# A change to a kernel

A Trainium2 kernel in raw Bass. Each change is traced through the code before it is run; then its result is given, and at the end why.

## The inputs

From the reference program:

~~~python
kernel_name = 'mk_gnn_resnorm_d4_gnn_r32_c984d5'
~~~

The reference program's inputs, by name, type and shape:

~~~text
x: float32 [3125, 32]
src: int32 [100000]
dst: int32 [100000]
edge_type_86: int32 [100000]
L0_gnn_weight: float32 [16, 32, 32]
L0_gnn_w_comp: float32 [86, 16]
L0_gnn_self_loop_weight: float32 [32, 32]
L0_gnn_A1_w: float32 [32, 32]
L0_gnn_A1_b: float32 [32]
L0_gnn_A2_w: float32 [32, 32]
L0_gnn_A2_b: float32 [32]
L0_gnn_rel_emb: float32 [86, 32]
L2_gnn_attn_w: float32 [64]
~~~

## The kernel

This version passes the check below. Parts that the changes do not touch are left out, as marked.

~~~python
from contextlib import ExitStack
from math import sqrt
import concourse.bass as bass
from concourse import mybir
F32, I32 = mybir.dt.float32, mybir.dt.int32
I8, BF16, F16, FP8, U8 = mybir.dt.int8, mybir.dt.bfloat16, mybir.dt.float16, mybir.dt.float8e4, mybir.dt.uint8
ALU, ACT, AX = mybir.AluOpType, mybir.ActivationFunctionType, mybir.AxisListType
P = 128
NODES, FEAT = 3125, 32
BLOCKS = -(-NODES // P)
NODES_PAD = BLOCKS * P
EDGES = 100000
TILES = -(-EDGES // P)
RELS, BASES = 86, 16
ROW = 64
BANK = 512
CHUNKS = [(c, min(BANK, NODES - c)) for c in range(0, NODES, BANK)]
# ... lines 18 to 22 left out
EDGE_COLS = 4
EDGES_PAD = TILES * P
SLOTS = 4
GROUPS = -(-TILES // SLOTS)
WINDOW = SLOTS * P
GROUPED = GROUPS * WINDOW
PAGE = 20
STARTS = (0, 1, 5, 9)
WIDTH = 11
HOTS = WIDTH + 1
PAIR_DSTS = (8, WIDTH, WIDTH, HOTS)
PAIRS = PAGE * BLOCKS
LINE = 7
LINES = GROUPS // LINE
BATCH = 4
BATCHES = GROUPS // BATCH
AHEAD = 21
SIDES = 14
# ... lines 41 to 43 left out
STORE_DELAY = SIDES + 10
LINE_AHEAD = 4
# ... lines 46 to 51 stand in the diff
REL_COLS = SCORED + BASES
SIDE = RELS + PAGE
PROJ = 2 * FEAT + SCORED
PROJ_AT, PROJ_PER_BANK = 100, 5
assert LINES * LINE == GROUPS == BATCHES * BATCH and PAIRS <= BANK and LINE_ROWS * LINE_GROUPS == GROUPS
# ... lines 57 to 60 left out
SET = 4
SETS = -(-BLOCKS // SET)
SUM_AT = 72
SOFT = FEAT + 1
# ... lines 65 to 79 left out
class Chain:
    def __init__(self, eng, sem):
        self.eng, self.sem, self.count, self.loops = eng, sem, 0, []
    def value(self):
        total = self.count
        for var, per_turn, _, _ in self.loops:
            total = var * per_turn + total
        return total
    def link(self, instruction):
        self.step(instruction)
        self.wait()
# ... lines 91 to 97 left out
    def leave(self):
        _, per_turn, turns, start = self.loops.pop()
        assert self.count - start == per_turn, (self.count - start, per_turn)
        self.count = start + turns * per_turn
class Carver:
    def __init__(self, whole, words):
        self.whole, self.words, self.at = whole, words, 0
    def cut(self, cols, dt=F32, n=P, n0=0):
        size = {F32: 4, I32: 4, BF16: 2, F16: 2, FP8: 1, U8: 1}[dt]
        words = -(-cols * size // 4)
        ap = self.whole[n0:n0 + n, self.at:self.at + words]
# ... lines 109 to 115 stand in the diff
        def sb(name, shape, dt=F32):
            return ctx.enter_context(nc.sbuf_tensor(name, shape, dt))
        def sem(name):
            return ctx.enter_context(nc.semaphore(name))
        feat_table = nc.dram_tensor("feat_table", [NODES_PAD, ROW], F32, kind="Internal").ap()
        dst_table = nc.dram_tensor("dst_table", [NODES_PAD, FEAT], F32, kind="Internal").ap()
# ... lines 122 to 127 stand in the diff
        dst_rows = sb("dst_rows", [P, BLOCKS, FEAT])
        agg = sb("agg", [P, BLOCKS, FEAT + 1])
        work = sb("work", [P, BLOCKS, FEAT])
# ... lines 131 to 137 stand in the diff
        rel_emb_t = sb("rel_emb_t", [FEAT, RELS])
        wc = sb("wc", [BASES, RELS])
        wb = sb("wb", [BASES, FEAT * FEAT])
        sl = sb("sl", [FEAT, FEAT])
# ... lines 142 to 144 left out
        ident = sb("ident", [P, P])
        ones = sb("ones", [P, P])
        eps = sb("eps", [P, 1])
        spare = sb("spare", [P, 1])
# ... lines 149 to 154 stand in the diff
        ADJ_WORDS = -(-BLOCKS * ADJ_COLS // 4)
        adj_words = sb("adj_words", [P, ADJ_WORDS])
# ... lines 157 to 163 left out
        last_edge = old.cut(BLOCKS * EDGE_COLS, I32).rearrange("p (b c) -> p b c", b=BLOCKS)
        rel_rows = old.cut(REL_ROW, n=RELS)
        last_no, last_src = old.cut(BLOCKS, I32), old.cut(BLOCKS, I32)
        zeros = old.cut(BANK)
# ... lines 168 to 174 stand in the diff
        base_t = stay.cut(GROUPS + 1, I32)
        row_f, pair_of, dst_off, last_off_1 = [stay.cut(GROUPS * SLOTS).rearrange("p (g k) -> p g k", k=SLOTS)
# ... lines 177 to 182 stand in the diff
        dst_t, next_t = [prep.cut(GROUPS * SLOTS, I32).rearrange("p (g k) -> p g k", k=SLOTS) for _ in range(2)]
        block_of = prep.cut(GROUPS * SLOTS, I32).rearrange("p (g k) -> p g k", k=SLOTS)
        bad_words = prep.cut(GROUPS * SLOTS)
        bad = bad_words.rearrange("p (g k) -> p g k", k=SLOTS)
        row_of = bad_words.bitcast(I32).rearrange("p (g k) -> p g k", k=SLOTS)
        carried = prep.cut(GROUPS)
# ... lines 189 to 198 stand in the diff
        score, weight_e = [sweep.cut(2 * SLOTS).rearrange("p (h k) -> p h k", h=2) for _ in range(2)]
        dst_hot = sweep.cut(2 * LINE * SLOTS * HOTS, BF16).rearrange("p (h g k d) -> p h g k d", h=2, g=LINE, k=SLOTS)
        weighted = sweep.cut(SLOTS * HOTS).rearrange("p (k d) -> p k d", k=SLOTS)
# ... lines 202 to 204 left out
        mixed = sweep.cut(2 * SLOTS * HOTS * MIXES).rearrange("p (h k d m) -> p h k d m", h=2, k=SLOTS, d=HOTS)
# ... lines 206 to 208 left out
        pages = page_fp8.rearrange("p (u b d) -> p u b d", u=PAGES, d=PAGE)
        page_bytes = page_fp8.bitcast(U8).rearrange("p (u b d) -> p u b d", u=PAGES, d=PAGE)
# ... lines 211 to 217 stand in the diff
        restart = dense.cut(BLOCKS * FEAT).rearrange("p (b f) -> p b f", b=BLOCKS)
        keep, unscale, last_keep = dense.cut(BLOCKS), dense.cut(BLOCKS), dense.cut(BLOCKS)
# ... lines 220 to 242 left out
        ps = ctx.enter_context(nc.psum_tensor("ps", [P, 8 * BANK], F32))
        def ps_block(b, cols, n=P, first_bank=0):
            at = first_bank * BANK + b * ROW
            return ps[0:n, at:at + cols]
        def ps_blocks(cols, b0, b1, n=P):
# ... lines 248 to 262 left out
        inputs_loaded = sem("inputs_loaded")
# ... lines 264 to 269 left out
        projected = sem("projected")
        lines_made, lines_stored = sem("lines_made"), sem("lines_stored")
        q_made = sem("q_made")
        parts_split, parts_stored = sem("parts_split"), sem("parts_stored")
        rows_made, rows_stored = sem("rows_made"), sem("rows_stored")
        bad_counted, bad_summed = sem("bad_counted"), sem("bad_summed")
        flag_ready = sem("flag_ready")
        gathered = [sem(f"gathered_{u}") for u in range(AHEAD)]
# ... lines 278 to 283 stand in the diff
        squared, counts_copied = sem("squared"), sem("counts_copied")
        score_ready, weight_ready = sem("score_ready"), sem("weight_ready")
        mixed_ready, mixed_used, sumsT_copied = sem("mixed_ready"), sem("mixed_used"), sem("sumsT_copied")
# ... lines 287 to 320 left out
        lastT_out, lastT_ready, current_out = sem("lastT_out"), sem("lastT_ready"), sem("current_out")
        root_in, root_out = sem("root_in"), sem("root_out")
# ... lines 323 to 329 stand in the diff
        TABLES = {P_REL: 2, P_SUM: 3, P_MAX: 5, P_SOFT: 6, P_OUTDEG: 6, P_PROP: 7}
        def either(eng, if_sorted, if_counted, otherwise):
# ... lines 332 to 341 left out
        def _(sp):
            sp.dma_start(src_t, src_cols).then_inc(src_loaded, 16)
            for to, of in ((dst_t, dst_cols.rearrange("p (g k) -> p g k", k=SLOTS)),
                           (next_t, next_cols.rearrange("p (g k) -> p g k", k=SLOTS)), (base_t, bases),
                           (dst_line, dst_rows_in), (rel_line, rel_rows_in)):
                sp.dma_start(to, of).then_inc(edges_loaded, 16)
# ... lines 348 to 352 left out
            for q in range(0, P, FEAT):
                loads.append((mix[q:q + FEAT, 0:BASES, :], weight.rearrange("m (i o) -> i m o", i=FEAT)))
                loads.append((mix[q:q + FEAT, BASES, :], self_loop))
            assert len(loads) == LOADS
            for dst, src in loads:
# ... lines 358 to 370 stand in the diff
                    sp.wait_ge(moved_copied, c + 1)
                    if g >= 1:
                        sp.wait_ge(rows_paged, 16 * g)
                    sp.dma_start(agg_table[bass.ds(base, PAGE), :], agg_rows[n * PAGE:(n + 1) * PAGE, c % ROW_PAGES, :])\
                      .then_inc(rows_paged, 16)
                for g in range(GROUPS):
                    if g % LINE == 0:
# ... lines 378 to 390 stand in the diff
                    if g >= STORE_DELAY:
                        store_rows(g - STORE_DELAY)
                for g in range(GROUPS - STORE_DELAY, GROUPS):
                    store_rows(g)
                sp.wait_ge(rows_paged, 16 * GROUPS)
                sp.dma_start(agg[:, 0:BLOCKS - 1, 0:FEAT], agg_table[0:(BLOCKS - 1) * P, :].rearrange("(b p) f -> p b f", p=P))\
                  .then_inc(agg_loaded, 16)
                last = rows_of(BLOCKS - 1)
                sp.dma_start(agg[0:last, BLOCKS - 1, 0:FEAT], agg_table[(BLOCKS - 1) * P:NODES, :]).then_inc(agg_loaded, 16)
            def run_dense():
                by_block = out.rearrange("(b p) f -> p b f", p=P)
                for nth, (b0, b1) in enumerate(((0, EARLY), (EARLY, BLOCKS))):
                    sp.wait_ge(result_ready, nth + 1)
# ... lines 404 to 409 stand in the diff
                def load_tiles(base):
                    with sp.Fori(0, TILES) as t:
                        sp.wait_ge(tile_done, t + (base + 1))
                        sp.dma_start(edge[:], edges[bass.ds(t * P, P), :]).then_inc(edge_in, 16)
                for p in range(P_PROP):
                    sp.wait_ge(table_ready[p], 1)
                    if p in (P_SUM, P_MAX):
                        sp.dma_start(table, rows[:]).then_inc(table_stored, 16)
# ... lines 418 to 422 left out
                with sp.Fori(0, STEPS) as s:
                    sp.wait_ge(table_ready[P_PROP], s + 1)
                    sp.dma_start(table, rows[:]).then_inc(table_stored, 16)
# ... lines 426 to 431 left out
        def _(pool):
            def numbers(to, pattern, base, step):
                pool.iota(to, pattern=pattern, base=base, channel_multiplier=step,
                          allow_small_or_imprecise_dtypes=True).then_inc(constants_made, 1)
            numbers(pair_no[:], [[1, HOTS * BLOCKS]], 0, 0)
# ... lines 437 to 442 stand in the diff
                               pattern=[[-1, P]], channel_multiplier=1).then_inc(constants_made, 1)
            def gather(to, table, index, done):
# ... lines 445 to 447 left out
            def gather_group(g):
                for t in range(g * SLOTS, min((g + 1) * SLOTS, TILES)):
# ... lines 450 to 460 stand in the diff
                    .then_inc(range_out, 1)
            def run_general():
                pool.wait_ge(rows_stored, 16)
# ... lines 464 to 497 left out
        def _(pe):
            pe.wait_ge(inputs_loaded, 16 * LOADS)
            pe.wait_ge(constants_made, CONSTANTS)
            for b in range(BLOCKS):
                mm = nc.tensor.matmul(ps[0:FEAT, b * P:(b + 1) * P], x[:, b, :], ident[:], start=True, stop=True)
                if b % 4 == 3 or b == BLOCKS - 1:
                    mm.then_inc(xT_out, 1)
# ... lines 505 to 509 left out
            for b in range(BLOCKS):
# ... lines 511 to 514 left out
                if b % PROJ_PER_BANK == PROJ_PER_BANK - 1:
                    mm.then_inc(projected, 1)
# ... lines 517 to 519 left out
            def run_sweep():
                pe.wait_ge(sweep_cleared, 1)
                def fetch(g):
# ... lines 523 to 527 left out
                    for k in range(SLOTS):
                        at = FETCHED + g % 2 * BANK + k * REL_COLS
                        e = g % LINE * WINDOW + k * P
                        for j in range(3):
                            mm = nc.tensor.matmul(ps[:, at:at + REL_COLS], lines[:, c % 2, e:e + P], side[:, g % SIDES, j, :],
                                                  start=(j == 0), stop=(j == 2))
                    mm.then_inc(fetched, 1)
                def count(g):
                    pe.wait_ge(pairs_ready, g + 1)
                    pe.wait_ge(row_hot_ready, g + 1)
                    at, h = COUNTS + g % 2 * BANK, g % 2
                    counted_to = 1 if g else 0
                    for k in range(SLOTS):
                        first, end = STARTS[k], STARTS[k] + min(PAIR_DSTS[k], WIDTH)
                        for d0, d1 in ((first, counted_to), (counted_to, end)):
                            if d1 > d0:
                                mm = nc.tensor.matmul(ps[:, at + d0 * BLOCKS:at + d1 * BLOCKS], row_hot[:, h, k, :],
# ... lines 545 to 547 left out
                    if g + 1 < GROUPS:
# ... lines 549 to 551 left out
                        mm = nc.tensor.matmul(ps[:, to:to + BLOCKS], row_hot[:, h, SLOTS - 1, :],
                                              pair_hot[:, h, SLOTS - 1, WIDTH * BLOCKS:HOTS * BLOCKS], start=True, stop=False)
                    mm.then_inc(pairs_used, 1)
                def sum_mixed(g):
                    pe.wait_ge(mixed_ready, g + 1)
                    at, h, u = MIXED + g % 2 * BANK, g % 2, g % AHEAD
                    for q in range(SLOTS):
                        first = STARTS[q] * MIXES
                        mm = nc.tensor.matmul(ps[q * FEAT:(q + 1) * FEAT, at + first:at + first + WIDTH * MIXES],
                                              xp[:, u, q, 0:FEAT], mixed[:, h, q, 0:WIDTH, :].rearrange("p d m -> p (d m)"),
                                              start=True, stop=True, tile_position=(0, q * FEAT))
                    if g + 1 < GROUPS:
# ... lines 564 to 566 left out
                        mm = nc.tensor.matmul(ps[q * FEAT:(q + 1) * FEAT, to:to + MIXES], xp[:, u, q, 0:FEAT],
                                              mixed[:, h, q, WIDTH, :], start=True, stop=True, tile_position=(0, q * FEAT))
                    mm.then_inc(mixed_used, 1)
                def times_bases(c):
                    pe.wait_ge(sumsT_copied, (c + 1) * BATCH)
                    pe.wait_ge(moved_copied, c)
                    for m in range(MIXES):
# ... lines 574 to 579 stand in the diff
                fetch(0)
                count(0)
                for g in range(GROUPS):
# ... lines 583 to 588 stand in the diff
                times_bases(BATCHES - 1)
                pe.wait_ge(flags_counted, 1)
                nc.tensor.matmul(ps[:, SMALL:SMALL + 1], ones[:], flag_parts[:, 0:1], start=True, stop=True)\
                  .then_inc(flags_summed, 1)
            def run_dense():
                def first_propagation():
                    last_block = BLOCKS - 1
                    def first_products(j, first, last):
                        for b in range(first, last):
                            mm = nc.tensor.matmul(ps[:, first_at(j):first_at(j) + 2 * FEAT], adj[:, b, j * P:(j + 1) * P],
# ... lines 599 to 606 left out
                    for n in range(SETS):
                        for j in range(*set_blocks(n)):
                            mm = first_products(j, second, BLOCKS)
                        mm.then_inc(set_summed, 1)
                def neighbour_sum(before, half, cols):
                    parts_before = before if before == 0 else before - SETS + len(halves)
                    for n in range(SETS):
                        blocks = range(n * SET, min((n + 1) * SET, BLOCKS))
# ... lines 615 to 617 left out
                        for first, last in spans:
                            for j in blocks:
                                at = sum_at(n, j % SET)
                                for b in range(first, last):
                                    if n == 0 and j == 0 and b % SET == 0:
                                        pe.wait_ge(parts_ready, parts_before + (b // SET + 1))
                                    mm = nc.tensor.matmul(ps[:, at:at + cols], adj[:, b, j * P:(j + 1) * P],
                                                          parts[:, half, b, 0:cols],
                                                          start=(b == 0), stop=(b == BLOCKS - 1))
                        mm.then_inc(set_summed, 1)
                neighbour_sum(0, 1, PARTS)
                pe.wait_ge(s_dst_ready, 1)
                for b in range(BLOCKS):
                    mm = nc.tensor.matmul(ps[:, b * P:(b + 1) * P], s_dst[:, b:b + 1].to_broadcast([P, P]), ident[:],
                                          start=True, stop=True)
                    if b % 4 == 3 or b == BLOCKS - 1:
                        mm.then_inc(score_row_out, 1)
# ... lines 635 to 638 left out
                def all_sums(b):
# ... lines 640 to 643 left out
                    if b == BLOCKS - 1:
                        mm.then_inc(all_summed, 1)
# ... lines 646 to 651 left out
                for b in range(BLOCKS):
# ... lines 653 to 660 left out
                    mm.then_inc(above_used, 1)
# ... lines 662 to 666 left out
            def run_general():
# ... lines 668 to 670 left out
                mm.then_inc(relations_out, 1)
                pe.sem_inc(tile_done, 1)
                def edge_sums(p, tile):
# ... lines 674 to 676 left out
                    with pe.Fori(0, TILES) as t:
# ... lines 678 to 681 left out
                        mm.then_inc(tile_done, 1)
                    for c, w in CHUNKS:
                        mm = nc.tensor.matmul(ps[0:cols, c:c + w], zeros[:, 0:cols], zeros[:, 0:w], start=False, stop=True)
                    mm.then_inc(sums_out, 1)
                def to_nodes(p, nth):
# ... lines 687 to 691 left out
                    mm.then_inc(nodes_out, 1)
                def top_to_nodes(nth):
# ... lines 694 to 698 left out
                    mm.then_inc(top_out, 1)
                for p in range(P_PROP):
# ... lines 701 to 704 left out
                    if p == P_REL:
# ... lines 706 to 711 left out
                        mm.then_inc(lastT_out, 1)
# ... lines 713 to 716 left out
                        mm.then_inc(current_out, 1)
# ... lines 718 to 725 left out
        def _(act):
            a = nc.scalar
            act.wait_ge(inputs_loaded, 16 * LOADS)
            act.wait_ge(small_out, 1)
            a.copy(a12[:, 2 * FEAT:PROJ], ps[0:SCORED, SMALL:SMALL + SCORED])
            a.copy(rel_side[:, 0:SCORED], ps[0:RELS, SMALL + 64:SMALL + 64 + SCORED]).then_inc(small_copied, 1)
# ... lines 732 to 736 left out
            for n in range(BLOCKS // PROJ_PER_BANK):
                act.wait_ge(projected, n + 1)
                last = a.copy(q_whole[:, n * PROJ_PER_BANK:(n + 1) * PROJ_PER_BANK, :], proj_blocks(n, 2 * FEAT, PROJ))
            last.then_inc(q_made, 1)
# ... lines 741 to 744 left out
            last.then_inc(rows_made, 1)
            def run_sweep():
                act.wait_ge(sweep_cleared, 1)
                def make_rows(g):
# ... lines 749 to 753 left out
                    last.then_inc(row_distances, 1)
# ... lines 755 to 767 left out
                def copy_sums(g):
                    act.wait_ge(mixed_used, g + 1)
# ... lines 770 to 773 left out
                    a.copy(sumsT[:, c % 2, n * PAGE:(n + 1) * PAGE, :].rearrange("p d m -> p (d m)"),
                           ps[:, at:at + PAGE * MIXES]).then_inc(sumsT_copied, 1)
                def copy_moved(c):
# ... lines 777 to 779 left out
                    a.copy(agg_rows[:, c % ROW_PAGES, :], ps[0:BATCH * PAGE, MOVED:MOVED + FEAT]).then_inc(moved_copied, 1)
# ... lines 781 to 806 left out
            def run_dense():
# ... lines 808 to 823 left out
                def copy_score_row(first, last):
                    for c in range(first, last):
                        at, w = CHUNKS[c]
                        act.wait_ge(score_row_out, c + 1)
                        a.copy(score_row[:, at:at + w], ps[:, at:at + w]).then_inc(score_row_copied, 1)
# ... lines 829 to 860 left out
            def run_general():
# ... lines 862 to 869 left out
                with act.Fori(0, TILES) as t:
                    act.wait_ge(score_out, t + (TILES + 1))
# ... lines 872 to 883 left out
        def _(dve):
# ... lines 885 to 898 left out
            def split(link, whole, rest, to):
                link(v.tensor_copy(to[0], whole))
                link(v.tensor_tensor(rest, whole, to[0], ALU.subtract))
                link(v.tensor_copy(to[1], rest))
                link(v.tensor_tensor(to[2], rest, to[1], ALU.subtract))
# ... lines 904 to 951 left out
            link(v.scalar_tensor_tensor(out=pair_of, in0=dst_off, scalar=float(BLOCKS), in1=block_of,
                                        op0=ALU.mult, op1=ALU.add))
            link(v.tensor_tensor(last_off_1, dst_t, next_t, ALU.not_equal))
            link(v.scalar_tensor_tensor(out=last_off_1, in0=dst_off, scalar=1.0, in1=last_off_1, op0=ALU.add, op1=ALU.mult))
# ... lines 956 to 961 stand in the diff
            dve.wait_ge(inputs_loaded, 16 * LOADS)
            split(link, rel_side[:], rel_rest, [rel_parts[:, j, :] for j in range(3)])
            link(v.tensor_copy(side[0:RELS], rel_parts.unsqueeze(1).to_broadcast([RELS, SIDES, 3, REL_COLS])))
# ... lines 965 to 973 left out
            link(v.tensor_copy(flags[0:1, 0:1], wide[:, 0:1]))
# ... lines 975 to 988 stand in the diff
                dve.sem_inc(sweep_cleared, 1)
                def make_line(g):
                    c = g // LINE
                    if g % LINE == 0:
                        dve.wait_ge(line_in[c % 2], 32 * (c // 2 + 1))
                    own = lines[:, c % 2, g % LINE * WINDOW:(g % LINE + 1) * WINDOW]
                    v.tensor_scalar(own, own, side_no[0:SIDE, 1:2], None, ALU.is_equal).then_inc(lines_ready, 1)
# ... lines 996 to 1002 stand in the diff
                    h = g % 2
                    if g >= 2:
                        dve.wait_ge(pairs_used, g - 1)
                    for k in range(SLOTS):
# ... lines 1007 to 1009 left out
                        last = v.tensor_scalar(pair_hot[:, h, k, 0:n], pair_no[:, 0:n], pair_of[:, g, k:k + 1], None,
                                               ALU.is_equal)
                    last.then_inc(pairs_ready, 1)
                def fetched_of(g):
                    at = FETCHED + g % 2 * BANK
# ... lines 1015 to 1023 stand in the diff
                    own_hot = dst_hot[:, g // LINE % 2, g % LINE]
# ... lines 1025 to 1031 stand in the diff
                                                .to_broadcast([P, SLOTS, HOTS]), scalar=0.0, in1=own_hot,
                                                op0=ALU.max, op1=ALU.mult))
                    n = [P, SLOTS, HOTS, BASES]
# ... lines 1035 to 1040 stand in the diff
                make_pairs(0)
                for g in range(GROUPS):
                    score_edges(g)
                    if g + 1 < GROUPS:
                        make_pairs(g + 1)
                    if g + LINE_AHEAD < GROUPS:
# ... lines 1047 to 1052 stand in the diff
                link(v.tensor_scalar(flag_parts[:, 0:1], flag_parts[:, 1:2], float(ADJ_MAX ** 2), None, ALU.is_gt))
                dve.sem_inc(flags_counted, 1)
# ... lines 1055 to 1057 left out
            def run_dense():
# ... lines 1059 to 1081 left out
                def summed(n, cols):
                    b0, b1 = set_blocks(n)
                    to_next = BANK if n == 0 else SUM_AT
                    blocks = ps[:, sum_at(n, 0):sum_at(n, 0) + SET * to_next].rearrange("p (k c) -> p k c", c=to_next)
# ... lines 1086 to 1153 left out
                for b in range(BLOCKS):
                    if b >= MASKS:
                        dve.wait_ge(above_used, b - MASKS + 1)
                    if b in BY_SCALAR:
                        n = BY_SCALAR.index(b)
                        dve.wait_ge(scalar_masks, n + 1)
                        v.scalar_tensor_tensor(out=above_words[:, b % MASKS, 0:words], in0=mask_words[:, 2 + n % 2, 0:words],
                                               scalar=all_but_lowest, in1=adj_ints[:, b, 0:words],
                                               op0=ALU.bitwise_and, op1=ALU.bitwise_and).then_inc(above_ready, 1)
                    else:
# ... lines 1164 to 1168 left out
                        v.tensor_tensor(above_words[:, b % MASKS, 0:words], mask_words[:, n % 2, 0:words],
                                        adj_ints[:, b, 0:words], ALU.bitwise_and).then_inc(above_ready, 1)
# ... lines 1171 to 1252 left out
            def run_general():
# ... lines 1254 to 1376 left out
                with dve.Fori(0, TILES) as t:
# ... lines 1378 to 1383 left out
                    dve.wait_ge(weight_out, t + (TILES + 1))
# ... lines 1385 to 1438 left out
def kernel(**inputs):
# ... lines 1440 to 1443 left out
    x_pad = np.zeros((NODES_PAD, FEAT), x.dtype)
    x_pad[:NODES] = x
    edges = np.zeros((EDGES_PAD, EDGE_COLS), np.int32)
# ... lines 1447 to 1449 left out
    grouped = np.zeros((GROUPED, 3), np.int32)
    grouped[:, 0:2] = NOWHERE
    grouped[:EDGES] = edges[:EDGES, 0:3]
    after = np.full((GROUPED,), NOWHERE, np.int32)
    after[:-1] = grouped[1:, 1]
    bases = np.full((P, GROUPS + 1), NOWHERE, np.int32)
    bases[:, :GROUPS] = grouped[::WINDOW, 1]
    def columns(of):
        return of.reshape(-1, P).T
    def with_bias(w, b):
# ... lines 1460 to 1466 stand in the diff
        "weight": np.asarray(inputs["L0_gnn_weight"]).reshape(BASES, FEAT * FEAT),
        "w_comp": np.asarray(inputs["L0_gnn_w_comp"]),
# ... lines 1469 to 1479 left out
    gnn(nc, out=out, **aps)
    r = run_bass_kernel_spmd(nc, [arrays], core_ids=[0])
    return r.results[0]["out"][:NODES]
~~~

## The check

Each version is built for the chip and then run in the instruction-level simulator with its race detector on. The run must end, and the outputs must be finite and agree with the reference within bounds. A version can fail by a data race, a semaphore race, a deadlock, NaN or inf, wrong values, a read of memory that it has not written, or a refusal by the build. The simulator fills memory that was never written with NaN and refuses most reads of bytes that still belong to an earlier tile.

## Change 1, to the kernel above

~~~diff
--- before.py
+++ after.py
@@ -46,6 +46,13 @@
 LINE_ROWS = 98
 LINE_GROUPS = GROUPS // LINE_ROWS
 NOWHERE = NODES_PAD - 1
+PICK_AT, PICKS = LINE + 3, LINES - 1
+PICKED = range(PICK_AT, PICK_AT + PICKS * LINE, LINE)
+PICK_WIDE = 4
+PICK_DEEP = -(-BLOCKS // PICK_WIDE)
+FIRST_STORED = 5
+FIRST_SIDES = FIRST_STORED * P // PAGE - 1
+HOTS_AT = ((1, range(0, 4)), (2, range(4, PICK_DEEP)))
 ROWS_BY_SCALAR = 1
 MIXES = BASES + 1
 SCORED = FEAT + 1
@@ -109,7 +116,7 @@
         self.at += words
         assert self.at <= self.words, (self.at, self.words)
         return (ap if dt == F32 else ap.bitcast(dt))[:, 0:cols]
-def gnn(nc, x_pad, edges, src_cols, dst_cols, next_cols, bases, dst_rows_in, rel_rows_in, a1_rows, a2_rows, rel_emb_cols,
+def gnn(nc, x_pad, edges, src_cols, pick_rows, dst_cols, next_cols, bases, dst_rows_in, rel_rows_in, a1_rows, a2_rows, rel_emb_cols,
          weight, w_comp, w_comp_t, self_loop, a1_t, a2_t, rel_emb, attn_w, out):
     ctx = ExitStack()
     with ctx:
@@ -122,6 +129,7 @@
         dst_parts = nc.dram_tensor("dst_parts", [NODES_PAD, 3 * REL_COLS], BF16, kind="Internal").ap()
         agg_table = nc.dram_tensor("agg_table", [NODES_PAD, FEAT], F32, kind="Internal").ap()
         line_table = nc.dram_tensor("line_table", [2, GROUPED], BF16, kind="Internal").ap()
+        pick_table = nc.dram_tensor("pick_table", [PICKS, WINDOW], F16, kind="Internal").ap()
         rel_table = nc.dram_tensor("rel_table", [RELS, REL_ROW], F32, kind="Internal").ap()
         x = sb("x", [P, BLOCKS, FEAT])
         rows = sb("rows", [P, BLOCKS, ROW])
@@ -131,7 +139,7 @@
         stat = sb("stat", [P, 4, BLOCKS])
         src_norm = sb("src_norm", [P, BLOCKS])
         dst_norm = sb("dst_norm", [P, BLOCKS])
-        aggT = sb("aggT", [FEAT + 1, NODES_PAD])
+        aggT = sb("aggT", [P, NODES_PAD])
         a12 = sb("a12", [FEAT + 1, PROJ])
         a1_n = sb("a1_n", [FEAT, SCORED])
         a2_n = sb("a2_n", [FEAT, SCORED])
@@ -149,6 +157,8 @@
         pair_no = sb("pair_no", [P, HOTS * BLOCKS], F16)
         row_no = sb("row_no", [P, P], BF16)
         hot_no = sb("hot_no", [P, HOTS], BF16)
+        next_no = sb("next_no", [P, HOTS], BF16)
+        pick_no = sb("pick_no", [P, PICK_DEEP])
         side_no = sb("side_no", [P, 2])
         flags = sb("flags", [1, 2], I32)
         flag_parts = sb("flag_parts", [P, 8])
@@ -168,7 +178,7 @@
         edge, src_row, dst_row = old.cut(EDGE_COLS, I32), old.cut(ROW), old.cut(FEAT)
         score_g, edge_no, val = old.cut(4), old.cut(1), old.cut(FEAT + 1)
         start_g = old.cut(BLOCKS * FEAT).rearrange("p (b f) -> p b f", b=BLOCKS)
-        ARENA = 21650
+        ARENA = 22390
         arena = sb("arena", [P, ARENA])
         stay = Carver(arena, ARENA)
         src_t = stay.cut(GROUPS * SLOTS, I32)
@@ -177,6 +187,16 @@
                                             for _ in range(4)]
         xp = stay.cut(AHEAD * SLOTS * SCORED).rearrange("p (u k c) -> p u k c", u=AHEAD, k=SLOTS)
         side = stay.cut(SIDES * 3 * REL_COLS, BF16, n=SIDE).rearrange("p (u j c) -> p u j c", u=SIDES, j=3)
+        codes = stay.cut(2 * WINDOW, F16).rearrange("p (h e) -> p h e", h=2)
+        pick_mask = stay.cut(PICKS * SLOTS * PICK_WIDE, F16).rearrange("p (c k w) -> p c k w", c=PICKS, k=SLOTS)
+        pick = Carver(aggT, NODES_PAD)
+        pick.at = NODES_PAD - (PICK_DEEP * WINDOW + 3 * PICK_DEEP * PICK_WIDE * FEAT) // 2
+        x_parts = pick.cut(3 * PICK_DEEP * PICK_WIDE * FEAT, BF16).rearrange("p (t b f) -> p t b f", t=3, f=FEAT)
+        pick.at = 0
+        pick_hot = pick.cut(PICK_DEEP * WINDOW, BF16).rearrange("p (j e) -> p j e", j=PICK_DEEP)
+        q_parts = aggT[:, 0:BLOCKS * 3 * REL_COLS // 2 + 1].bitcast(BF16)[:, 0:BLOCKS * 3 * REL_COLS]\
+            .rearrange("p (b j c) -> p b j c", b=BLOCKS, j=3)
+        picked = work[:].rearrange("p b f -> p (b f)")[:, 0:SLOTS * PICK_WIDE * FEAT]
         prep = Carver(arena, ARENA)
         prep.at = stay.at
         xT = prep.cut(NODES_PAD, n=FEAT + 1)
@@ -189,10 +209,13 @@
         rel_line, dst_line = [prep.cut(LINE_GROUPS * WINDOW, I32, n=LINE_ROWS) for _ in range(2)]
         line_parts = prep.cut(2 * LINE_GROUPS * WINDOW, BF16, n=LINE_ROWS).rearrange("p (j e) -> p j e", j=2)
         q_whole, q_rest = [prep.cut(BLOCKS * SCORED).rearrange("p (b c) -> p b c", b=BLOCKS) for _ in range(2)]
-        q_parts = prep.cut(BLOCKS * 3 * REL_COLS, BF16).rearrange("p (b j c) -> p b j c", b=BLOCKS, j=3)
         rel_parts = prep.cut(3 * REL_COLS, BF16, n=RELS).rearrange("p (j c) -> p j c", j=3)
         rel_rest = prep.cut(REL_COLS, n=RELS)
         norm_parts = prep.cut(2 * FEAT + 4, n=1)
+        pick_line, pick_high = rel_line[0:PICKS, 0:WINDOW], rel_line[0:PICKS, WINDOW:2 * WINDOW]
+        pick_low = dst_line[0:PICKS, 0:WINDOW]
+        pick_codes = dst_line[0:PICKS, WINDOW:2 * WINDOW].bitcast(F16)[:, 0:WINDOW]
+        pick_of = carried.bitcast(I32)[:, 0:PICKS * SLOTS].rearrange("p (c k) -> p c k", c=PICKS)
         sweep = Carver(arena, ARENA)
         sweep.at = stay.at
         lines = sweep.cut(2 * LINE * WINDOW, BF16, n=SIDE).rearrange("p (h e) -> p h e", h=2)
@@ -211,7 +234,7 @@
         agg_rows = sweep.cut(ROW_PAGES * FEAT, n=BATCH * PAGE).rearrange("p (h f) -> p h f", f=FEAT)
         nothing = sweep.cut(BANK, BF16, n=1)
         square_sums = sweep.cut(GROUPS)
-        HOT_NO_AT = 7 * BANK + 256
+        PICK_AT_BANK = 7 * BANK
         COUNTS, FETCHED, MIXED, MOVED, SMALL = [bank * BANK for bank in (0, 2, 4, 6, 7)]
         dense = Carver(arena, ARENA)
         parts = dense.cut(2 * BLOCKS * (PARTS + 1), F16).rearrange("p (s b c) -> p s b c", s=2, b=BLOCKS)
@@ -278,6 +301,9 @@
         line_in = [sem(f"line_in_{h}") for h in range(2)]
         side_in = [sem(f"side_in_{u}") for u in range(SIDES)]
         side_made = sem("side_made")
+        pick_loaded, codes_made, codes_stored = sem("pick_loaded"), sem("codes_made"), sem("codes_stored")
+        code_in = [sem(f"code_in_{h}") for h in range(2)]
+        pick_hots, pick_out, pick_read = sem("pick_hots"), sem("pick_out"), sem("pick_read")
         lines_ready, fetched = sem("lines_ready"), sem("fetched")
         row_distances, row_hot_ready = sem("row_distances"), sem("row_hot_ready")
         pairs_ready, pairs_used = sem("pairs_ready"), sem("pairs_used")
@@ -323,7 +349,7 @@
         result_ready, stored = sem("result_ready"), sem("stored")
         LOADS = 19
         EDGE_LOADS = 5
-        CONSTANTS = 6
+        CONSTANTS = 7
         serial = {p: p * TILES for p in range(6)}
         summed = [p for p in range(6) if p != P_MAX]
         nth_sum = {p: n + 1 for n, p in enumerate(summed)}
@@ -358,13 +384,25 @@
                 sp.dma_start(dst, src).then_inc(inputs_loaded, 16)
             sp.wait_ge(lines_made, 1)
             sp.dma_start(line_table.rearrange("j (p e) -> p j e", p=LINE_ROWS), line_parts).then_inc(lines_stored, 16)
+            sp.dma_start(pick_line, pick_rows).then_inc(pick_loaded, 16)
+            sp.wait_ge(codes_made, 1)
+            sp.dma_start(pick_table, pick_codes).then_inc(codes_stored, 16)
+            def load_lines(c):
+                of = slice(c * LINE * WINDOW, (c + 1) * LINE * WINDOW)
+                sp.dma_start(lines[0:RELS, c % 2, :], line_table[0:1, of].to_broadcast([RELS, LINE * WINDOW]))\
+                  .then_inc(line_in[c % 2], 16)
+                sp.dma_start(lines[RELS:SIDE, c % 2, :], line_table[1:2, of].to_broadcast([PAGE, LINE * WINDOW]))\
+                  .then_inc(line_in[c % 2], 16)
+            sp.wait_ge(lines_stored, 16)
+            sp.wait_ge(projected, BLOCKS // PROJ_PER_BANK)
+            load_lines(0)
             sp.wait_ge(parts_split, 1)
-            sp.dma_start(dst_parts.rearrange("(b p) (j c) -> p b j c", p=P, j=3), q_parts).then_inc(parts_stored, 16)
-            sp.wait_ge(rows_made, 1)
-            sp.dma_start(feat_table.rearrange("(b p) c -> p b c", p=P), rows[:]).then_inc(rows_stored, 16)
+            by_block = dst_parts.rearrange("(b p) (j c) -> p b j c", p=P, j=3)
+            for b0, b1 in ((0, FIRST_STORED), (FIRST_STORED, BLOCKS)):
+                sp.dma_start(by_block[:, b0:b1], q_parts[:, b0:b1]).then_inc(parts_stored, 16)
             def run_sweep():
-                sp.wait_ge(lines_stored, 16)
                 sp.wait_ge(parts_stored, 16)
+                sp.wait_ge(codes_stored, 16)
                 def store_rows(g):
                     c, n = g // BATCH, g % BATCH
                     base = sp.value_load(base_t[0:1, g:g + 1], min_val=0, max_val=NODES_PAD - PAGE)
@@ -378,13 +416,17 @@
                         c = g // LINE
                         if c >= 2:
                             sp.wait_ge(fetched, (c - 1) * LINE)
-                        of = slice(c * LINE * WINDOW, (c + 1) * LINE * WINDOW)
-                        sp.dma_start(lines[0:RELS, c % 2, :], line_table[0:1, of].to_broadcast([RELS, LINE * WINDOW]))\
-                          .then_inc(line_in[c % 2], 16)
-                        sp.dma_start(lines[RELS:SIDE, c % 2, :], line_table[1:2, of].to_broadcast([PAGE, LINE * WINDOW]))\
-                          .then_inc(line_in[c % 2], 16)
+                        if c >= 1:
+                            load_lines(c)
+                        if c < PICKS:
+                            if c >= 2:
+                                sp.wait_ge(pick_hots, c - 1)
+                            sp.dma_start(codes[:, c % 2, :], pick_table[c:c + 1, :].to_broadcast([P, WINDOW]))\
+                              .then_inc(code_in[c % 2], 16)
                     if g >= SIDES:
                         sp.wait_ge(fetched, g - SIDES + 1)
+                    if g == FIRST_SIDES:
+                        sp.wait_ge(parts_stored, 32)
                     base = sp.value_load(base_t[0:1, g:g + 1], min_val=0, max_val=NODES_PAD - PAGE)
                     sp.dma_start(side[RELS:SIDE, g % SIDES].rearrange("d j c -> d (j c)"),
                                  dst_parts[bass.ds(base, PAGE), :]).then_inc(side_in[g % SIDES], 16)
@@ -404,6 +446,7 @@
                     sp.dma_start(by_block[:, b0:b1, :], x[:, b0:b1, :]).then_inc(stored, 16)
                 sp.wait_ge(stored, 32)
             def run_general():
+                sp.dma_start(feat_table.rearrange("(b p) c -> p b c", p=P), rows[:]).then_inc(rows_stored, 16)
                 sp.dma_start(rel_rows[:, 0:FEAT], rel_emb).then_inc(embedding_in, 16)
                 table = feat_table.rearrange("(b p) c -> p b c", p=P)
                 dtable = dst_table.rearrange("(b p) c -> p b c", p=P)
@@ -437,6 +480,7 @@
             numbers(row_no[:], [[1, P]], 0, 0)
             numbers(hot_no[:], [[1, HOTS]], 0, 0)
             numbers(side_no[:, 0:1], [[1, 1]], 0, 1)
+            numbers(pick_no[:], [[P, PICK_DEEP]], 0, 1)
             pool.memset(ident[:], 0.0).then_inc(constants_made, 1)
             pool.wait_ge(constants_made, CONSTANTS - 1)
             pool.affine_select(out=ident[:], in_=ident[:], compare_op=ALU.not_equal, fill=1.0, base=0,
@@ -450,11 +494,13 @@
                     gather(xp[:, g % AHEAD, t % SLOTS, 0:FEAT], x_pad, src_t[:, t:t + 1], gathered[g % AHEAD])
             pool.wait_ge(src_loaded, 16)
             for g in range(AHEAD):
-                gather_group(g)
+                if g not in PICKED:
+                    gather_group(g)
             def run_sweep():
                 for g in range(AHEAD, GROUPS):
-                    pool.wait_ge(mixed_used, g - AHEAD + 1)
-                    gather_group(g)
+                    if g not in PICKED:
+                        pool.wait_ge(mixed_used, g - AHEAD + 1)
+                        gather_group(g)
             def run_dense():
                 pool.wait_ge(range_in, 1)
                 pool.partition_all_reduce(spread_of[:, 1:2], spread_of[:, 0:1], P, bass.bass_isa.ReduceOp.max)\
@@ -574,6 +620,18 @@
                         mm = nc.tensor.matmul(ps[0:BATCH * PAGE, MOVED:MOVED + FEAT], sumsT[:, c % 2, :, m], mix[:, m, :],
                                               start=(m == 0), stop=(m == MIXES - 1))
                     mm.then_inc(moved_out, 1)
+                def pick_tile(c, k):
+                    if k == 0:
+                        pe.wait_ge(pick_hots, c + 1)
+                        pe.wait_ge(pick_read, c)
+                    at = PICK_AT_BANK + k * PICK_WIDE * FEAT
+                    for j in range(PICK_DEEP):
+                        for t in range(3):
+                            mm = nc.tensor.matmul(ps[:, at:at + PICK_WIDE * FEAT], pick_hot[:, j, k * P:(k + 1) * P],
+                                                  x_parts[:, t, j * PICK_WIDE:(j + 1) * PICK_WIDE, :]
+                                                  .rearrange("p b f -> p (b f)"),
+                                                  start=(j == 0 and t == 0), stop=(j == PICK_DEEP - 1 and t == 2))
+                    mm.then_inc(pick_out, 1)
                 for bank in range(2):
                     nc.tensor.matmul(ps[:, MIXED + bank * BANK:MIXED + bank * BANK + PAGE * MIXES], nothing[:, 0:P],
                                      nothing[:, 0:PAGE * MIXES], start=True, stop=True)
@@ -583,6 +641,8 @@
                     if g + 1 < GROUPS:
                         fetch(g + 1)
                         count(g + 1)
+                    if g // LINE < PICKS and g % LINE >= LINE - SLOTS:
+                        pick_tile(g // LINE, g % LINE - (LINE - SLOTS))
                     sum_mixed(g)
                     if g % BATCH == 1 and g > BATCH:
                         times_bases(g // BATCH - 1)
@@ -956,6 +1016,18 @@
             dve.wait_ge(constants_made, CONSTANTS)
             link(v.tensor_scalar(side_no[:, 1:2], side_no[:, 0:1], float(RELS), float(RELS), ALU.is_ge, ALU.mult))
             link(v.tensor_tensor(side_no[:, 1:2], side_no[:, 0:1], side_no[:, 1:2], ALU.subtract))
+            link(v.tensor_scalar(next_no[:], hot_no[:], 1.0, None, ALU.add))
+            dve.wait_ge(pick_loaded, 16)
+            link(v.tensor_scalar(pick_high, pick_line, 9, 7, ALU.logical_shift_right, ALU.logical_shift_left))
+            link(v.tensor_scalar(pick_low, pick_line, P - 1, None, ALU.bitwise_and))
+            link(v.tensor_tensor(pick_codes, pick_high, pick_low, ALU.add))
+            dve.sem_inc(codes_made, 1)
+            link(v.tensor_scalar(pick_of, block_of[:, PICK_AT::LINE, :][:, 0:PICKS, :], PICK_WIDE - 1, None, ALU.bitwise_and))
+            for w in range(PICK_WIDE):
+                link(v.tensor_scalar(pick_mask[:, :, :, w], pick_of, float(w), None, ALU.is_equal))
+            dve.wait_ge(inputs_loaded, 16 * LOADS)
+            link(v.memset(x_parts[:, :, BLOCKS:PICK_DEEP * PICK_WIDE, :], 0.0))
+            split(link, x[:], work[:], [x_parts[:, t, 0:BLOCKS, :] for t in range(3)])
             dve.wait_ge(q_made, 1)
             split(link, q_whole, q_rest, [q_parts[:, :, j, 0:SCORED] for j in range(3)])
             dve.sem_inc(parts_split, 1)
@@ -975,14 +1047,10 @@
             link(v.tensor_copy(flags[0:1, 1:2], wide[:, 0:1]))
             dve.wait_ge(rows_made, 1)
             dve.wait_ge(lines_stored, 16)
-            dve.wait_ge(parts_stored, 16)
             dve.sem_inc(flag_ready, 1)
             def run_sweep():
                 chain = Chain(dve, sweep_steps)
                 link, step = chain.link, chain.step
-                hot_no_ps, next_no_ps = [ps[:, HOT_NO_AT + n * HOTS:HOT_NO_AT + (n + 1) * HOTS] for n in range(2)]
-                link(v.tensor_copy(hot_no_ps, hot_no[:]))
-                link(v.tensor_scalar(next_no_ps, hot_no[:], 1.0, None, ALU.add))
                 link(v.memset(nothing, 0.0))
                 link(v.memset(square_sums, 0.0))
                 link(v.memset(adj_bytes[:, :, NODES - PAGE:ADJ_COLS], 0))
@@ -996,7 +1064,7 @@
                 def make_dst_hot(c):
                     n = [P, LINE * SLOTS, HOTS]
                     link(v.tensor_tensor(dst_hot[:, c % 2].rearrange("p g k d -> p (g k) d"),
-                                         hot_no_ps.unsqueeze(1).to_broadcast(n),
+                                         hot_no[:].unsqueeze(1).to_broadcast(n),
                                          dst_off[:, c * LINE:(c + 1) * LINE, :].rearrange("p g k -> p (g k)").unsqueeze(2)
                                          .to_broadcast(n), ALU.is_equal))
                 def make_pairs(g):
@@ -1015,9 +1083,10 @@
                     return ps[:, at:at + SLOTS * REL_COLS].rearrange("p (k c) -> p k c", k=SLOTS)
                 def score_edges(g):
                     dve.wait_ge(fetched, g + 1)
-                    tiles = min((g + 1) * SLOTS, TILES) - g * SLOTS
-                    earlier = sum(min((n + 1) * SLOTS, TILES) - n * SLOTS for n in range(g % AHEAD, g, AHEAD))
-                    dve.wait_ge(gathered[g % AHEAD], 16 * (earlier + tiles))
+                    if g not in PICKED:
+                        tiles = sum(min((n + 1) * SLOTS, TILES) - n * SLOTS for n in range(g % AHEAD, g + 1, AHEAD)
+                                    if n not in PICKED)
+                        dve.wait_ge(gathered[g % AHEAD], 16 * tiles)
                     link(v.tensor_tensor(product, fetched_of(g)[:, :, 0:SCORED], xp[:, g % AHEAD], ALU.mult))
                     v.tensor_reduce(score[:, g % 2, :], product, AX.X, ALU.add).then_inc(score_ready, 1)
                 def make_mixed(g):
@@ -1025,7 +1094,7 @@
                     if g >= 2:
                         dve.wait_ge(mixed_used, g - 1)
                     n = [P, SLOTS, HOTS]
-                    v.tensor_tensor(mixed[:, g % 2, :, :, BASES], next_no_ps.unsqueeze(1).to_broadcast(n),
+                    v.tensor_tensor(mixed[:, g % 2, :, :, BASES], next_no[:].unsqueeze(1).to_broadcast(n),
                                     last_off_1[:, g, :].unsqueeze(2).to_broadcast(n), ALU.is_equal)
                     dve.wait_ge(weight_ready, g + 1)
                     link(v.scalar_tensor_tensor(out=weighted, in0=weight_e[:, g % 2, :].unsqueeze(2)
@@ -1035,6 +1104,26 @@
                     v.tensor_tensor(mixed[:, g % 2, :, :, 0:BASES],
                                     fetched_of(g)[:, :, SCORED:REL_COLS].unsqueeze(2).to_broadcast(n),
                                     weighted.unsqueeze(3).to_broadcast(n), ALU.mult).then_inc(mixed_ready, 1)
+                def make_pick_hots(c, group):
+                    at, blocks = HOTS_AT[group]
+                    if group == 0:
+                        if c == 0:
+                            dve.wait_ge(parts_stored, 32)
+                        dve.wait_ge(code_in[c % 2], 16 * (c // 2 + 1))
+                    for j in blocks:
+                        last = v.tensor_scalar(pick_hot[:, j, :], codes[:, c % 2, :], pick_no[:, j:j + 1], None, ALU.is_equal)
+                    if group == len(HOTS_AT) - 1:
+                        last.then_inc(pick_hots, 1)
+                def read_picked(c):
+                    dve.wait_ge(pick_out, SLOTS * (c + 1))
+                    n = [P, SLOTS * PICK_WIDE, FEAT]
+                    link(v.tensor_tensor(picked.rearrange("p (w f) -> p w f", f=FEAT),
+                                         ps[:, PICK_AT_BANK:PICK_AT_BANK + SLOTS * PICK_WIDE * FEAT]
+                                         .rearrange("p (w f) -> p w f", f=FEAT),
+                                         pick_mask[:, c].rearrange("p k w -> p (k w)").unsqueeze(2).to_broadcast(n), ALU.mult))
+                    dve.sem_inc(pick_read, 1)
+                    link(v.tensor_reduce(xp[:, PICKED[c] % AHEAD, :, 0:FEAT],
+                                         picked.rearrange("p (k w f) -> p k f w", k=SLOTS, w=PICK_WIDE), AX.X, ALU.add))
                 for g in range(LINE_AHEAD):
                     make_line(g)
                 make_dst_hot(0)
@@ -1047,6 +1136,11 @@
                         make_line(g + LINE_AHEAD)
                     if g % LINE == 3 and g // LINE + 1 < LINES:
                         make_dst_hot(g // LINE + 1)
+                    for group, (at, _) in enumerate(HOTS_AT):
+                        if g % LINE == at and g // LINE < PICKS:
+                            make_pick_hots(g // LINE, group)
+                    if g % LINE == 0 and 1 <= g // LINE <= PICKS:
+                        read_picked(g // LINE - 1)
                     make_mixed(g)
                 dve.wait_ge(pages_moved, GROUPS)
                 link(v.tensor_reduce(flag_parts[:, 1:2], square_sums, AX.X, ALU.max))
@@ -1460,7 +1554,7 @@
         return np.concatenate([np.asarray(inputs[w]).T, np.asarray(inputs[b])[None]], 0)
     arrays = {
         "x_pad": x_pad, "edges": edges,
-        "src_cols": columns(grouped[:, 0]), "dst_cols": columns(grouped[:, 1]), "next_cols": columns(after), "bases": bases,
+        "src_cols": columns(grouped[:, 0]), "pick_rows": grouped[:, 0].reshape(GROUPS, WINDOW)[PICK_AT::LINE][:PICKS], "dst_cols": columns(grouped[:, 1]), "next_cols": columns(after), "bases": bases,
         "dst_rows_in": grouped[:, 1].reshape(LINE_ROWS, -1), "rel_rows_in": grouped[:, 2].reshape(LINE_ROWS, -1),
         "a1_rows": with_bias("L0_gnn_A1_w", "L0_gnn_A1_b").T, "a2_rows": with_bias("L0_gnn_A2_w", "L0_gnn_A2_b").T,
         "rel_emb_cols": np.asarray(inputs["L0_gnn_rel_emb"]).T,
~~~

### Trace

1. Hunks in order.
 - Constants: PICK_AT=10, PICKS=27, PICKED=10,17,…,192, PICK_WIDE=4, PICK_DEEP=7, FIRST_STORED=5, FIRST_SIDES=31.
 - Signature gains `pick_rows`; DRAM gains `pick_table`; `aggT` grows to 128 partitions.
 - New `next_no` and `pick_no`; ARENA goes 21650→22390.
 - `codes` and `pick_mask` are cut from `stay`; `x_parts`, `pick_hot`, `q_parts` go into `aggT`; `picked` goes into `work`. Pick temporaries alias `rel_line`, `dst_line` and `carried`.
 - `HOT_NO_AT` goes; bank 7 becomes the pick bank. New semaphores; CONSTANTS=7.
 - SP: code store, early `load_lines(0)`, split `dst_parts` store, `feat_table` store moved to general.
 - Pool: `pick_no`, gathers skip PICKED.
 - PE: `pick_tile`. DVE: codes, masks, `x_parts`, hots, `read_picked`; one `parts_stored` wait removed. Host: `pick_rows`.

2. Do the index sets agree? 10+26·7=192<196, and `[PICK_AT::LINE]` of 196 groups gives exactly 27 rows, so `pick_rows` is [27,512]. All picked groups are 3 mod 7, so their `xp` slots are 3, 10 and 17. Of those slots only group 3 is gathered. For g=3 the tile sum is 4 and the wait is 64; for g=21 (slot 0) it is 8 tiles, 128. Both match the Pool's increments.

3. Codes. `pick_high` is (n>>9)<<7 and `pick_low` is n&127. The sum is at most 6·128+127=895, exact in F16. `pick_no[p,j]`=128j+p matches it. Node 3199 gives block 24, j=6, w=0. `block_of` enters `pair_of` with a factor BLOCKS on the destination offset, so it is the source block; its low two bits select w. The immediates fit the integer operations.

4. Space. `codes` takes 512 words and `pick_mask` 432 halves = 216 words; 728 fits in the 740 added. `aggT` already reserved its bytes on all partitions. The whole SBUF total cannot be formed from the printed lines.

5. Where do the `aggT` pieces lie? `pick.at = NODES_PAD - (PICK_DEEP * WINDOW + 3 * PICK_DEEP * PICK_WIDE * FEAT) // 2` is 3200-(3584+2688)//2 = 64. The first cut is `x_parts`: 2688 BF16 elements, 1344 words, so words 64 to 1408. Then `pick.at = 0`, and `pick_hot` takes 3584/2=1792 words: 0 to 1792. `q_parts` takes `aggT[:, 0:1838]`. The Carver's only assertion is on the end of the space, which passes. So `x_parts` lies wholly inside both `pick_hot` and `q_parts`. Question: is `x_parts` dead before either is written?

6. DVE order: `split(link, x[:], work[:], [x_parts...])`, then `dve.wait_ge(q_made, 1)`, then `split(... q_parts ...)`. The second split overwrites most of the feature parts with projected values. Nothing writes `x_parts` again in the printed code. At g=1, `make_pick_hots(0, 0)` writes j=0..3, words 0 to 1024; at g=2, group 1 writes j=4..6, words 1024 to 1792. Every word of `x_parts` now holds one-hot BF16 bits.

7. PE at g=3 starts `pick_tile(0,0)`: stationary `pick_hot[:, j, 0:128]`, moving `x_parts[:, t, 4j:4j+4, :]`. The moving operand is 0/1 data, not features. Each output is a sum of three selected 0/1 values, so it is 0 to 3 and finite. `read_picked(0)` at g=7 masks and reduces it into `xp[:, 10, :, 0:32]`. At g=10 `score_edges` and `sum_mixed` use these as the source features. The same happens for c=13 (group 101) and c=26 (group 192). 27 of 196 groups, about 13.8% of the edges, carry false features and false attention scores into `agg`.

8. Does this show as a race or as an unwritten read instead? `pick_hots` is raised on the last hot instruction and PE waits for c+1. The next line's hots (g=8) follow `dve.wait_ge(pick_out, SLOTS * (c + 1))` at g=7, when all four tiles are read. The DMA read of `q_parts` ends before the `parts_stored` 32 wait at g=1. All 1792 words are written. The overlap is ordered and initialised, so it can only give wrong numbers.

9. PSUM. Four tiles of 128 columns fill bank 7. `start` is raised once per tile, after the previous tile's accumulation has ended; the Trainium skill's PSUM page says this clears bits, not data, so earlier tiles survive. `pick_read` counts c before the next line's first tile. DVE has one PSUM input there, the other being `pick_mask` in SBUF.

10. Deadlock? PE's tiles at g=3..6 need hots made at DVE g=1,2, before `make_mixed` of those groups. DVE at g=7 needs PE's tile at g=6, issued before `sum_mixed(6)`; `mixed_ready` 6 is already out. SP waits `pick_hots` c-1 before reusing a codes half; for c=2 that is 1, reached at DVE g=2. Line 2's loads come after `fetched` 7, with no ring.

11. Early `load_lines(0)` writes words 0 to 1792 of the sweep part, inside `xT` (3200 words). `projected` 5 is the last projection. That closes the new overlap.

12. Removed wait. `q_parts` has left the arena, so the sweep's arena writes no longer touch it. `pick_codes` is still in `prep`, at words 8068 to 8324 past `stay`, and DVE does not wait for `codes_stored` itself. SP does before the side loads, so `fetched` 1 covers DVE from `score_edges(0)` on. Whether an earlier sweep clear lies on those words depends on left-out cuts. It remains a possible race, not a shown one.

13. `dst_parts`: the first store covers rows 0 to 639. At g=30 a base of at most 600 reads through 619; from g=31 SP waits for 32. The bound on the base rests on the page width checked by the sorted path's flags, whose lines are left out.

14. Weighing. The `x_parts` overlap is certain on every schedule that takes the sweep, with finite false features for 27 groups; an error of order one on an eighth of the messages should exceed the bounds. The `codes_stored` ordering is only possible and rests on unseen layout. The forecast is wrong values.

Verdict before the run: it gives wrong values (chance of passing: 4 in 100).

### Result

The version failed with a semaphore race.

~~~text
SemaphoreRace: SP (I-102) waits for semaphore $115 parts_stored >= 16, which can be met by SP (I-87) (incremented it to 16) and also by SP (I-88) (incremented it to 32): on hardware the wait may pass after either.
~~~

## Trying a fix

The message concerns `sp.wait_ge(parts_stored, 16)` in `run_sweep`. The change split one store into two, and both stores (I-87, I-88) add 16 to `parts_stored` with nothing between them. Completion order across DMA engines is free, so a count of 16 need not mean blocks 0 to 4 have landed, although the first side loads read them. The first store can be waited for before the second is issued. Moving the wait there needs no new semaphore; both waits for 32 count everything. One more fault and one doubt are dealt with. By steps 5 to 7, `x_parts` at words 64 to 1408 is overwritten; starting at 3200 - 1344 = 1856 clears `q_parts`, which ends at 1838. Step 12 left open whether the sweep may reuse `pick_codes` before its store ends, so DVE waits for `codes_stored`.

~~~diff
--- before.py
+++ after.py
@@ -191,5 +191,5 @@
         pick_mask = stay.cut(PICKS * SLOTS * PICK_WIDE, F16).rearrange("p (c k w) -> p c k w", c=PICKS, k=SLOTS)
         pick = Carver(aggT, NODES_PAD)
-        pick.at = NODES_PAD - (PICK_DEEP * WINDOW + 3 * PICK_DEEP * PICK_WIDE * FEAT) // 2
+        pick.at = NODES_PAD - 3 * PICK_DEEP * PICK_WIDE * FEAT // 2
         x_parts = pick.cut(3 * PICK_DEEP * PICK_WIDE * FEAT, BF16).rearrange("p (t b f) -> p t b f", t=3, f=FEAT)
         pick.at = 0
@@ -400,7 +400,8 @@
             by_block = dst_parts.rearrange("(b p) (j c) -> p b j c", p=P, j=3)
             for b0, b1 in ((0, FIRST_STORED), (FIRST_STORED, BLOCKS)):
+                if b0:
+                    sp.wait_ge(parts_stored, 16)
                 sp.dma_start(by_block[:, b0:b1], q_parts[:, b0:b1]).then_inc(parts_stored, 16)
             def run_sweep():
-                sp.wait_ge(parts_stored, 16)
                 sp.wait_ge(codes_stored, 16)
                 def store_rows(g):
@@ -1048,4 +1049,5 @@
             dve.wait_ge(rows_made, 1)
             dve.wait_ge(lines_stored, 16)
+            dve.wait_ge(codes_stored, 16)
             dve.sem_inc(flag_ready, 1)
             def run_sweep():
~~~

The second increment of `parts_stored` now follows the wait for the first, so 16 has one meaning and 32 counts both. `x_parts` ends exactly at word 3200, which the Carver allows, and stays clear of `pick_hot` (to 1792) and `q_parts`. The added DVE wait depends only on SP work that follows `codes_made`, so no cycle arises. Left-out uses of `aggT` or the early `load_lines(0)` could still hide a race, but a pass is likely. Chance of passing: 77 in 100.

The patched version passed the check.

The run confirms the patched version as a whole; no hunk was tested alone, and it was not run on a chip. The moved wait cures the race and gives up the overlap of the two stores. The new start of `x_parts` removes an overlap that the code shows, though no run showed its wrong values. The DVE wait on `codes_stored` rests on left-out cuts and may be more order than needed.

## Why change 1 failed

The rule that decides the case is in the Trainium skill's DMA page: when two DMAs in flight share a semaphore, the engine increments of both can fill an intermediate count, and one queue does not fix completion order. An increment that a wait did not count is safe if it is ordered after that wait, or after the increments that were counted. The second store's was ordered after neither. Before the change a single store of all `q_parts` raised the semaphore, so 16 could only mean that it had landed.

A chip is exposed too: side loads for groups below `FIRST_SIDES` may read rows of `dst_parts` that have not landed. Harm on a chip is not run.

The trace in hindsight. Step 13 fell short: "the first store covers rows 0 to 639. At g=30 a base of at most 600 reads through 619; from g=31 SP waits for 32." The rows are right, but the step took a value of 16 to mean that the first store had landed. Asking which increments can meet `wait_ge(parts_stored, 16)` would have shown the race. Step 8 used only the sound value 32. Step 14 weighed only the overlap and the `codes_stored` doubt, so its forecast of wrong values missed the reported failure.

The overlap in steps 5 to 7 recounts correctly and is a real second fault by the code, but its wrong values were not run: the semaphore race was reported first, and the patched version mends both together. The doubt of step 12 over `codes_stored` stays open, since the patched version adds that wait and no run left out that hunk alone.

To carry over. When several DMAs raise one semaphore, as after one DMA is split, list for every wait below the full total which increments could meet it, leaving out those ordered after the wait or after the increments it counts; issue order on one queue does not make the first 16 belong to the first DMA.
